# A change to a kernel

A Trainium2 kernel in Tile. Each change is traced through the code before it is run; then its result is given, and at the end why.

## The inputs

From the reference program:

~~~python
kernel_name = 'mk_seq_postln_d2_jaxref_r8_07a1cf'
~~~

The reference program's inputs, by name, type and shape:

~~~text
L0_attn_x: float32 [2, 1024, 128]
L0_attn_mask: bool [256, 256]
L0_attn_Wq: float32 [128, 128]
L0_attn_Wk: float32 [128, 128]
L0_attn_Wv: float32 [128, 128]
L0_attn_Wout: float32 [128, 128]
L0_ffn_wqkv: float32 [2, 128, 1536]
L0_ffn_q_scale: float32 [2, 64]
L0_ffn_k_scale: float32 [2, 64]
L0_ffn_wo: float32 [2, 512, 128]
L0_ffn_ln_g: float32 [2, 128]
L0_ffn_ln_b: float32 [2, 128]
L0_ffn_w1: float32 [2, 128, 682]
L0_ffn_b1: float32 [2, 682]
L0_ffn_w2: float32 [2, 341, 128]
L0_ffn_b2: float32 [2, 128]
L1_attn_Wq: float32 [2, 128, 128]
L1_attn_Wk: float32 [128, 128]
L1_attn_Wv: float32 [128, 128]
L1_attn_Wo: float32 [128, 256]
L1_ffn_gate_w: float32 [128, 8]
L1_ffn_fc_w: float32 [8, 128, 512]
L1_ffn_proj_w: float32 [8, 512, 128]
~~~

## The kernel

This version passes the check below. Parts that the changes do not touch are left out, as marked.

~~~python
from contextlib import ExitStack
import concourse.bass as bass
import concourse.tile as tile
from concourse import mybir
from concourse._compat import with_exitstack
F32 = mybir.dt.float32
AF = mybir.ActivationFunctionType
ALU = mybir.AluOpType
AX = mybir.AxisListType
P = 128
B = 2
T = 1024
D = 128
NBLK = 2
NT = 4
# ... lines 16 to 24 stand in the diff
    blocks = [(b, hf) for hf in range(NBLK) for b in range(B)]
    cp = ctx.enter_context(tc.tile_pool(name="const", bufs=1))
    xp = ctx.enter_context(tc.tile_pool(name="x", bufs=3))
    sp = ctx.enter_context(tc.tile_pool(name="small", bufs=3))
    psum = {}
    def big(name):
        return psum["b"].tile([P, 1024], F32, tag="big", name=name)
    def acc_bank(name):
        return psum["1"].tile([P, 512], F32, tag="acc", name=name)
    def one_bank(name):
        return psum["1"].tile([P, 512], F32, tag="one", name=name)
    cst = cp.tile([P, C_ALL], F32, name="cst")
    nc.sync.dma_start(cst[:, :C_BAND], a["cst"][:, :C_BAND])
    x = {}
    for b, hf in blocks:
        x[b, hf] = xp.tile([P, NT, D], F32, tag=f"x{b}{hf}", name=f"x0_{b}{hf}")
    for hf in range(NBLK):
        nc.sync.dma_start(
            x[0, hf], a["x"][0, hf * 512 : (hf + 1) * 512].rearrange("(t p) d -> p t d", p=P)
        )
    wa = cp.tile([P, 4, D], F32, name="wa")
    for n, w in enumerate(("Wq", "Wk", "Wv", "Wout")):
        nc.scalar.dma_start(wa[:, n, :], a[w])
    for hf in range(NBLK):
        nc.sync.dma_start(
            x[1, hf], a["x"][1, hf * 512 : (hf + 1) * 512].rearrange("(t p) d -> p t d", p=P)
        )
    nc.sync.dma_start(cst[:, C_BAND:], a["cst"][:, C_BAND:])
# ... lines 53 to 69 stand in the diff
        for i in range(n):
# ... lines 71 to 82 stand in the diff
            return psm.tile([P, 1024], F32, tag="mm", bufs=2, name=name)
        def exp_tile(name):
            return psm.tile([P, 512], F32, tag="ee", bufs=3, name=name)
        def acc_tile(name):
            return psm.tile([P, 512], F32, tag="aa", bufs=1, name=name)
        wpad = pool.tile([P, 2, 4, 4, 32], F32, name="wpad")
        nc.gpsimd.memset(wpad, 0.0)
        for n in range(2):
            nc.gpsimd.tensor_copy(
                wpad[:, n, :, :, 0:8].rearrange("p g h d -> p (g h) d"),
                wa[:, n, :].rearrange("p (h d) -> p h d", d=8),
            )
        nms = []
        for n in range(2):
            nm = pool.tile([P, 4, 4, 32], F32, name=f"nm{n}")
            nc.gpsimd.memset(nm, 0.0)
            nms.append(nm)
        vps = []
        for b in range(B):
            vp = pool.tile([P, 8, 16, 32], F32, name=f"vp{b}")
            nc.gpsimd.memset(vp, 1.0)
            vps.append(vp)
        xTs, zs, qks = {}, {}, {}
        def prepare_batch(b):
# ... lines 107 to 109 left out
            nc.scalar.copy(xT[:, :512], ps[:, :512])
            nc.vector.tensor_copy(xT[:, 512:], ps[:, 512:])
            xTs[b] = xT
            zs[b] = pool2.tile([P, 8, D], F32, tag="z", name=f"z{b}")
# ... lines 114 to 125 left out
        def project(u):
            b, g = divmod(u, 4)
            qT = pool2.tile([P, T], F32, tag="qT", name=f"qT{u}", bufs=3)
            kT = pool2.tile([P, T], F32, tag="kT", name=f"kT{u}", bufs=3)
            qks[u] = (qT, kT)
            for hf in range(2):
                for n, o in enumerate((qT, kT)):
                    part = o[:, hf * 512 : (hf + 1) * 512]
                    ps = exp_tile("ps_qk")
                    nc.tensor.matmul(
                        ps, wpad[:, n, g].rearrange("p h d -> p (h d)"),
                        xTs[b][:, hf * 512 : (hf + 1) * 512], start=True, stop=True,
                    )
                    if n == 0:
                        nc.scalar.activation(part, ps, AF.Copy, scale=8.0 ** -0.5)
                    else:
                        nc.scalar.activation(part, ps, AF.Identity, bias=onerow)
                    yield
        mxs = {}
        def max_matmuls(m, h):
            qT, kT = qks[m // 2]
# ... lines 147 to 150 left out
            for j in range(2):
                r = 32 * (2 * pair + j)
                nc.tensor.matmul(
                    s[:, j * 512 : (j + 1) * 512],
                    qT[r : r + 32, qt * P : (qt + 1) * P],
                    kT[r : r + 32, kh * 512 : (kh + 1) * 512],
# ... lines 157 to 168 left out
        def max_shift(m):
            qT, _ = qks[m // 2]
# ... lines 171 to 175 left out
        def exp_matmuls(m, h):
            qT, kT = qks[m // 2]
# ... lines 178 to 181 left out
            for j in range(2):
                head = 2 * (1 - pair) + j
# ... lines 184 to 196 left out
        def values_matmuls(m, kt):
# ... lines 198 to 206 left out
            if kt == 7:
                av = pool2.tile([P, 512], F32, tag="av", name="av")
                nc.scalar.copy(av, accs.pop(m))
                avs[m] = av
        avs = {}
        def values_divide(m):
            b, g = divmod(m // 2, 4)
            qh = m % 2
            av = avs.pop(m)
            ps = acc_tile("ps_av")
            transpose_tiles(ps, lambda i: av[:, i * P : (i + 1) * P], 4)
            psv = ps.rearrange("p (t h d) -> p t h d", t=4, h=4)
            rd = sp.tile([P, 4, 4], F32, tag="rd", name="rd")
            nc.vector.reciprocal(rd, psv[:, :, :, 8])
            nc.vector.tensor_mul(
# ... lines 222 to 224 left out
                psv[:, :, :, 0:8],
                rd.unsqueeze(3).to_broadcast([P, 4, 4, 8]),
            )
        def finish_batch(b):
# ... lines 229 to 231 left out
            nc.scalar.copy(zT[:, :512], ps[:, :512])
# ... lines 233 to 239 left out
            for hf in range(NBLK):
                y = xp.tile([P, NT, D], F32, tag="y", bufs=2, name=f"y{b}{hf}")
                nc.vector.scalar_tensor_tensor(
                    y.rearrange("p t d -> p (t d)"),
                    x[b, hf].rearrange("p t d -> p (t d)"), 2.0,
                    ps[:, hf * 512 : (hf + 1) * 512], ALU.mult, ALU.add,
                )
                xn = xp.tile([P, NT, D], F32, tag=f"x{b}{hf}", name=f"x1_{b}{hf}")
                layernorm(xn, y, NT)
                x[b, hf] = xn
        also = {}
        def at(step, f, *args):
            also.setdefault(step, []).append((f, args))
        UNITS, LATE = 16, 16 + AHEAD
        for m in range(UNITS):
            if m % 8 == 0 and m:
                at(16 * m - 14, prepare_batch, m // 8)
                at(16 * m - 4, prepare_values, m // 8)
            if m % 2 == 0 and m:
                parts = []
                for k in range(4):
                    at(16 * m - 10 + 2 * k, lambda parts=parts, u=m // 2: next(
                        parts[0] if parts else parts.append(project(u)) or parts[0], None))
            at(16 * m + 16, max_row, m)
            at(16 * m + 18, max_shift, m)
            for kt in range(8):
                at(LATE + 16 * m + 2 * kt + 5, values_matmuls, m, kt)
            at(LATE + 16 * m + 20, values_divide, m)
            if m % 8 == 7:
                at(LATE + 16 * m + 22, finish_batch, m // 8)
        prepare_batch(0)
        for _ in project(0):
            pass
        prepare_values(0)
        for t in range(LATE + 16 * UNITS + 24):
# ... lines 275 to 277 left out
            ss = exp_matmuls(me, he) if 0 <= me < UNITS else None
            if s is not None:
                max_reduce(m, h, s)
            if ss is not None:
                exp_apply(me, he, ss)
            for f, args in also.pop(t, ()):
                f(*args)
        assert not also
    HID = 341
    CH = [(0, 128), (128, 128), (256, 85)]
    def load_local(pool, layer):
        w = {}
        for name, shape in (
# ... lines 291 to 297 stand in the diff
            nc.sync.dma_start(w["sc"][:, 0, n, :], row.to_broadcast([P, 64]))
            nc.sync.dma_start(w["sc"][:, 1, n, 0:32], row[:, 32:64].to_broadcast([P, 32]))
            nc.sync.dma_start(w["sc"][:, 1, n, 32:64], row[:, 0:32].to_broadcast([P, 32]))
        nc.sync.dma_start(w["wo"], a["wo"][layer].rearrange("(c p) d -> p c d", p=P))
        nc.sync.dma_start(w["w1"], a["w1"][layer])
        for c, (c0, m) in enumerate(CH):
            nc.sync.dma_start(w["w2"][:m, c, :], a["w2"][layer, c0 : c0 + m, :])
            for n in range(2):
                nc.sync.dma_start(
                    w["b1"][:m, n, c : c + 1],
                    a["b1"][layer, n * HID + c0 : n * HID + c0 + m].unsqueeze(1),
                )
        nc.sync.dma_start(w["b2"], a["b2"][layer : layer + 1, :].to_broadcast([P, D]))
# ... lines 311 to 512 stand in the diff
        for b, hf in blocks:
            xb = x[b, hf]
            ps = one_bank("ps_xTc")
            transpose_tiles(ps, lambda i: xb[:, i, :], NT)
            xT = pool2.tile([P, 512], F32, tag="xTc", name="xTc")
            nc.scalar.copy(xT, ps)
            y = xp.tile([P, NT, D], F32, tag="y", bufs=2, name=f"yc{b}{hf}")
            for i in range(NT):
                t = hf * NT + i
                ps = big("ps_qkv")
                nc.tensor.matmul(
                    ps[:, :512], xT[:, i * P : (i + 1) * P], wc, start=True, stop=True
                )
                nc.scalar.copy(vs[b][:, t, :], ps[:, 384:512])
                q4 = ps[:, :384].rearrange("p (n s d) -> p n s d", n=3, s=2)
                t1 = pool2.tile([P, 3, 2, 64], F32, tag="t1c", name="t1c")
                t2 = pool2.tile([P, 3, 2, 64], F32, tag="t2c", name="t2c")
                nc.vector.tensor_mul(
                    t1.rearrange("p n s d -> p (n s) d"),
                    q4.rearrange("p n s d -> p (n s) d"),
                    cs[:, t, 0, :].unsqueeze(1).to_broadcast([P, 6, 64]),
                )
                nc.vector.tensor_mul(
                    t2.rearrange("p n s d -> p (n s) d"),
                    q4.rearrange("p n s d -> p (n s) d"),
                    cs[:, t, 1, :].unsqueeze(1).to_broadcast([P, 6, 64]),
                )
                rot = pool2.tile([P, 3, 2, 64], F32, tag="rotc", name="rotc")
                nc.gpsimd.tensor_sub(rot[:, :, 0, :], t1[:, :, 0, :], t2[:, :, 1, :])
                nc.gpsimd.tensor_add(rot[:, :, 1, :], t1[:, :, 1, :], t2[:, :, 0, :])
                ps = one_bank("ps_rotc")
                transpose_tiles(ps, lambda n: rot[:, n].rearrange("p s d -> p (s d)"), 3)
                qT = pool2.tile([P, 2, P], F32, tag="qTc", name="qTc")
                nc.scalar.activation(
                    qT.rearrange("p n q -> p (n q)"), ps[:, :256], AF.Copy, scale=float(D) ** -0.5
                )
                nc.vector.tensor_copy(kTs[b][:, t * P : (t + 1) * P], ps[:, 256:384])
                n_k = (t + 1) * P
                pc = pool2.tile([P, 2, T], F32, tag="pc", name="pc")
                sums = sp.tile([P, 2], F32, tag="sumc", name="sumc")
                nmx = sp.tile([P, 2], F32, tag="nmxc", name="nmxc")
                for n in range(2):
                    ps = big("ps_sc")
                    for k0 in range(0, n_k, 512):
                        k1 = min(k0 + 512, n_k)
                        nc.tensor.matmul(
                            ps[:, k0:k1], qT[:, n, :], kTs[b][:, k0:k1], start=True, stop=True
                        )
                    nc.vector.tensor_add(ps[:, n_k - P : n_k], ps[:, n_k - P : n_k], causal)
                    nc.vector.tensor_reduce(
                        nmx[:, n : n + 1], ps[:, :n_k], AX.X, ALU.max, negate=True
                    )
                    nc.scalar.activation(
                        pc[:, n, :n_k], ps[:, :n_k], AF.Exp,
                        bias=nmx[:, n : n + 1], accum_out=sums[:, n : n + 1],
                    )
                nc.vector.reciprocal(sums, sums)
                pT = pool2.tile([P, 8, 2, P], F32, tag="pTc", name="pTc")
                for k0 in range(0, t + 1, 4):
                    k1 = min(k0 + 4, t + 1)
                    ps = big("ps_pTc")
# ... lines 574 to 578 left out
                    copy = nc.scalar.copy if k0 else nc.vector.tensor_copy
                    copy(
                        pT[:, k0:k1].rearrange("p k n q -> p (k n q)"), ps[:, : 256 * (k1 - k0)]
                    )
                ot = acc_bank("ps_oc")
                for kt in range(t + 1):
                    nc.tensor.matmul(
                        ot[:, :256], vs[b][:, kt, :], pT[:, kt].rearrange("p n q -> p (n q)"),
                        start=(kt == 0), stop=(kt == t),
                    )
                oT = pool2.tile([P, 2, P], F32, tag="oTc", name="oTc")
                nc.scalar.copy(oT.rearrange("p n q -> p (n q)"), ot[:, :256])
                ps = one_bank("ps_woc")
                for n in range(2):
                    nc.tensor.matmul(
                        ps[:, n * P : (n + 1) * P], oT[:, n, :], woc[:, n, :],
# ... lines 595 to 605 left out
    def experts(pool2, gate, fc, proj):
        for b, hf in blocks:
            xb = x[b, hf]
# ... lines 609 to 611 left out
            nc.scalar.copy(xT, ps)
            ps = one_bank("ps_gate")
# ... lines 614 to 619 left out
            rev = revidx.unsqueeze(1).to_broadcast([P, NT, 8])
            def wide(v):
                return v.unsqueeze(2).to_broadcast([P, NT, 8])
            def tile8(tag):
                return sp.tile([P, NT, 8], F32, tag=tag, name=tag)
            def tile1(tag):
                return sp.tile([P, NT], F32, tag=tag, name=tag)
            mx = tile1("g_mx")
            nc.vector.reduce_max(mx, lg, axis=AX.X)
            ex = tile8("g_ex")
            nc.vector.tensor_sub(ex, lg, wide(mx))
            nc.scalar.activation(ex, ex, AF.Exp)
            def best(n):
                m = tile1(f"g_m{n}")
                nc.vector.reduce_max(m, ex, axis=AX.X)
# ... lines 635 to 637 left out
                at = tile1(f"g_at{n}")
                nc.vector.reduce_max(at, oh, axis=AX.X)
                nc.vector.tensor_tensor(oh, oh, wide(at), ALU.is_equal)
# ... lines 641 to 648 left out
            nc.vector.reciprocal(m1, m1)
            nc.vector.tensor_mul(won1, won1, wide(m1))
            ps = one_bank("ps_gT")
# ... lines 652 to 654 left out
            nc.scalar.copy(wT, ps[:8, :])
            oT = acc_bank("ps_moe")
            for e in range(8):
                psw = one_bank("ps_we")
                nc.tensor.matmul(
                    psw, cst[:8, C_SEL + e * P : C_SEL + (e + 1) * P], wT, start=True, stop=True
# ... lines 661 to 663 left out
                for f2 in range(2):
                    ps = big("ps_fc")
# ... lines 666 to 671 left out
                    g = pool2.tile([P, 2, 512], F32, tag="gm", name="gm", bufs=3)
                    nc.scalar.activation(g.rearrange("p f n -> p (f n)"), ps, AF.Gelu)
                    nc.vector.tensor_mul(g, g, we.unsqueeze(1).to_broadcast([P, 2, 512]))
                    for f in range(2):
                        first, last = e + f2 + f == 0, e == 7 and f2 + f == 2
                        nc.tensor.matmul(
                            oT, proj[:, e, 2 * f2 + f, :], g[:, f, :], start=first, stop=last
                        )
            oS = pool2.tile([P, 512], F32, tag="oS", name="oS")
            nc.scalar.copy(oS, oT)
            ps = one_bank("ps_om")
            transpose_tiles(ps, lambda i: oS[:, i * P : (i + 1) * P], NT)
            y = xp.tile([P, NT, D], F32, tag="y", bufs=2, name=f"ym{b}{hf}")
            nc.vector.tensor_add(y, ps.rearrange("p (t d) -> p t d", d=D), xb)
            xn = xp.tile([P, NT, D], F32, tag=f"x{b}{hf}", name=f"x4_{b}{hf}")
            layernorm(xn, y, NT)
            x[b, hf] = xn
    def store():
        for b, hf in blocks:
            nc.sync.dma_start(
# ... lines 692 to 698 stand in the diff
    nc.sync.dma_start(wc, a["wc"])
    cs = wl.tile([P, 8, 2, 64], F32, name="cs")
    nc.sync.dma_start(cs, a["cs"].rearrange("(t p) s d -> p t s d", p=P))
    woc = wl.tile([P, 2, D], F32, name="woc")
# ... lines 703 to 708 stand in the diff
        tc.tile_pool(name="psm", bufs=1, space=bass.MemoryType.PSUM) as psm,
# ... lines 710 to 719 stand in the diff
    for e in range(8):
        nc.sync.dma_start(fc[:, e, :], a["fc_w"][e])
        nc.sync.dma_start(proj[:, e], a["proj_w"][e].rearrange("(c p) d -> p c d", p=P))
    with tc.tile_pool(name="c1", bufs=1) as p1, tc.tile_pool(name="c2", bufs=2) as p2:
        second_attention(p1, p2, wc, woc, cs)
    with tc.tile_pool(name="m2", bufs=2) as p2:
        experts(p2, gate, fc, proj)
    store()
def _constants():
    import numpy as np
    f = np.float32
    cst = np.zeros((P, C_ALL), f)
    i = np.arange(P)
# ... lines 733 to 742 stand in the diff
    for e in range(8):
        cst[e, C_SEL + e * P : C_SEL + (e + 1) * P] = 1.0
    t = np.arange(T, dtype=f)
    half = np.arange(0, 64, 2, dtype=f)
    freqs = t[:, None] * (f(1.0) / f(10000.0) ** (half / f(64)))[None]
    base = (half + f(0.4 * 64)) / f(1.4 * 64)
    scale = base[None] ** ((t - f(T // 2)) / f(32))[:, None]
    cos, sin = np.cos(freqs), np.sin(freqs)
    tab = np.zeros((T, 2, 2, 64), f)
    for n, s in enumerate((scale * f(8.0), f(1.0) / scale)):
        tab[:, 0, n, :32] = tab[:, 0, n, 32:] = cos * s
        tab[:, 1, n, 32:] = sin * s
        tab[:, 1, n, :32] = -sin * s
    pos = np.arange(0, D, 2, dtype=f)
    ang = t[:, None] * (f(10000.0) ** (f(-2.0) * pos / f(D)))[None]
    cs = np.stack([np.cos(ang), np.sin(ang)], axis=1).astype(f)
    return {"cst": cst, "tab": tab, "cs": cs}
_PLAIN = {
    "x": "L0_attn_x", "Wq": "L0_attn_Wq", "Wk": "L0_attn_Wk", "Wv": "L0_attn_Wv", "Wout": "L0_attn_Wout",
    "wqkv": "L0_ffn_wqkv", "q_scale": "L0_ffn_q_scale", "k_scale": "L0_ffn_k_scale", "wo": "L0_ffn_wo",
    "ln_g": "L0_ffn_ln_g", "ln_b": "L0_ffn_ln_b", "w1": "L0_ffn_w1", "b1": "L0_ffn_b1",
    "w2": "L0_ffn_w2", "b2": "L0_ffn_b2",
    "gate_w": "L1_ffn_gate_w", "fc_w": "L1_ffn_fc_w", "proj_w": "L1_ffn_proj_w",
}
def kernel(**inputs):
    import numpy as np
    import concourse.bacc as bacc
    from concourse.bass_utils import run_bass_kernel_spmd
    data = {k: np.asarray(inputs[name]) for k, name in _PLAIN.items()}
    even_odd = np.concatenate([np.arange(0, D, 2), np.arange(1, D, 2)])
    wq, wk = np.asarray(inputs["L1_attn_Wq"]), np.asarray(inputs["L1_attn_Wk"])
    data["wc"] = np.concatenate(
        [wq[0].T[:, even_odd], wq[1].T[:, even_odd], wk.T[:, even_odd], np.asarray(inputs["L1_attn_Wv"]).T],
        axis=1,
    )
    data["woc"] = np.asarray(inputs["L1_attn_Wo"]).T
# ... lines 779 to 781 left out
    for k, v in data.items():
        v = np.ascontiguousarray(v)
        arrays[f"in_{k}"] = v
        aps[k] = nc.dram_tensor(f"in_{k}", v.shape, mybir.dt.from_np(v.dtype), kind="ExternalInput").ap()
    out = nc.dram_tensor("out", (B, T, D), F32, kind="ExternalOutput").ap()
# ... lines 787 to 790 left out
~~~

## The check

Each version is built for the chip and then run in the instruction-level simulator with its race detector on. The run must end, and the outputs must be finite and agree with the reference within bounds. A version can fail by a data race, a semaphore race, a deadlock, NaN or inf, wrong values, a read of memory that it has not written, or a refusal by the build. The simulator fills memory that was never written with NaN and refuses most reads of bytes that still belong to an earlier tile. Tile gives a tile its slot at its first write; tiles of one tag take their slots in the order in which the code first writes them, while other ready work may be reordered; a deadlock over slots is found when the kernel is built.

## Change 1, to the kernel above

~~~diff
--- before.py
+++ after.py
@@ -16,9 +16,9 @@
 EPS = 1e-5
 MASKED = -1.0e30
 C_ID, C_SH, C_CARRY, C_BAND, C_BAND0, C_CAUSAL, C_REV, C_ONE, C_SEL = (
-    0, 128, 256, 384, 576, 768, 896, 904, 905,
+    0, 128, 256, 384, 512, 640, 768, 776, 777,
 )
-C_ALL = 905 + 8 * 128
+C_ALL = 777 + 8 * 128
 @with_exitstack
 def transformer_kernel(ctx: ExitStack, tc: tile.TileContext, a, out):
     nc = tc.nc
@@ -53,17 +53,17 @@
     ident = cst[:, C_ID : C_ID + P]
     shift = cst[:, C_SH : C_SH + P]
     carry = cst[:, C_CARRY : C_CARRY + P]
-    band = cst[:, C_BAND : C_BAND + 192]
-    band0 = cst[:, C_BAND0 : C_BAND0 + 192]
+    band = cst[:, C_BAND : C_BAND + P]
+    band0 = cst[:, C_BAND0 : C_BAND0 + P]
     causal = cst[:, C_CAUSAL : C_CAUSAL + P]
     revidx = cst[:, C_REV : C_REV + 8]
     onerow = cst[:, C_ONE : C_ONE + 1]
-    eps = cp.tile([P, 1], F32, name="eps")
-    nc.vector.memset(eps, EPS)
+    neghalf = cp.tile([P, 1], F32, name="neghalf")
+    nc.vector.memset(neghalf, -0.5)
     def transpose_tiles(ps, src, n):
         for i in range(n):
             nc.tensor.transpose(ps[:, i * P : (i + 1) * P], src(i), ident)
-    def layernorm(o, y, n):
+    def norm_factors(y, n):
         st = sp.tile([P, n, 6], F32, tag="ln_st", name="ln_st")
         mv = sp.tile([P, n, 2], F32, tag="ln_mv", name="ln_mv")
         rs = sp.tile([P, n], F32, tag="ln_rs", name="ln_rs")
@@ -71,12 +71,17 @@
             nc.vector.bn_stats(st[:, i, :], y[:, i, :])
         for i in range(n):
             nc.vector.bn_aggr(mv[:, i, :], st[:, i, :])
-        nc.scalar.activation(rs, mv[:, :, 1], AF.Sqrt, bias=eps)
-        nc.vector.reciprocal(rs, rs)
+        nc.gpsimd.tensor_scalar_add(rs, mv[:, :, 1], EPS)
+        nc.gpsimd.tensor_tensor(rs, rs, neghalf.to_broadcast([P, n]), ALU.pow)
+        return mv, rs
+    def norm_apply(o, y, factors, n):
+        mv, rs = factors
         for i in range(n):
             nc.vector.tensor_scalar(
                 o[:, i, :], y[:, i, :], mv[:, i, 0:1], rs[:, i : i + 1], ALU.subtract, ALU.mult
             )
+    def layernorm(o, y, n):
+        norm_apply(o, y, norm_factors(y, n), n)
     AHEAD = 6
     def first_attention(pool, pool2, psm):
         def max_tile(name):
@@ -291,7 +296,7 @@
             ("wqkv", [P, 1536]), ("wo", [P, 4, D]), ("w1", [P, 2 * HID]), ("w2", [P, 3, D]),
             ("b1", [P, 2, 3]), ("b2", [P, D]), ("lng", [P, 1]), ("lnb", [P, 1]), ("sc", [P, 2, 2, 64]),
         ):
-            w[name] = pool.tile(shape, F32, tag=name, name=f"{name}_{layer}")
+            w[name] = pool.tile(shape, F32, tag=f"{name}{layer}", name=f"{name}_{layer}")
         nc.sync.dma_start(w["wqkv"], a["wqkv"][layer])
         for n, s in enumerate(("q_scale", "k_scale")):
             row = a[s][layer : layer + 1, :]
@@ -311,202 +316,300 @@
         nc.sync.dma_start(w["lng"], a["ln_g"][layer].unsqueeze(1))
         nc.sync.dma_start(w["lnb"], a["ln_b"][layer].unsqueeze(1))
         return w
-    def local_layers(pool, pool2, wpool, w, tab):
-        pms = []
-        for n in range(2):
-            pm = pool.tile([P, 8, 256], F32, name=f"pm{n}")
-            nc.gpsimd.memset(pm, 0.0)
-            pms.append(pm)
+    def local_layers(pool, pool2, psl, ws, tab):
+        def double(name):
+            return psl.tile([P, 1024], F32, tag="d", bufs=3, name=name)
+        def single(name):
+            return psl.tile([P, 512], F32, tag="s", bufs=2, name=name)
         x_in = dict(x)
+        tabls = []
         for layer in range(2):
-            if layer:
-                w = load_local(wpool, layer)
-            tabl = pool2.tile([P, 8, 2, 2, 64], F32, tag="tabl", name=f"tabl{layer}", bufs=1)
+            tabl = tab if layer else pool.tile([P, 8, 2, 2, 64], F32, name="tabl0")
             nc.gpsimd.tensor_mul(
                 tabl.rearrange("p t a b d -> p t (a b d)"),
                 tab.rearrange("p t a b d -> p t (a b d)"),
-                w["sc"].rearrange("p a b d -> p (a b d)").unsqueeze(1).to_broadcast([P, 8, 256]),
-            )
-            hTs, kTs, vs, x1s = {}, {}, {}, {}
-            for b, hf in blocks:
-                local_block(pool2, w, tabl, pms, b, hf, hTs, kTs, vs, x1s)
-        for b, hf in blocks:
+                ws[layer]["sc"].rearrange("p a b d -> p (a b d)").unsqueeze(1).to_broadcast([P, 8, 256]),
+            )
+            tabls.append(tabl)
+        vbufs, vhbufs = [], []
+        for n in range(5):
+            v = pool.tile([P, 8, 65], F32, name=f"vb{n}")
+            nc.gpsimd.memset(v[:, :, 64:65], 1.0)
+            vbufs.append(v)
+        for n in range(5):
+            vhbufs.append(pool.tile([P, 8, 65], F32, name=f"vh{n}"))
+        N = 32
+        tiles = [(layer, b, t) for layer in range(2) for t in range(8) for b in range(B)]
+        hTs, x1s, st = {}, {}, [{} for _ in range(N)]
+        def head(layer, b, hf):
+            xb = x[b, hf]
+            hT = pool2.tile([P, 513], F32, tag="hT", name="hT", bufs=4)
+            ps = single("ps_hT")
+            transpose_tiles(ps, lambda i: xb[:, i, :], NT)
+            nc.scalar.copy(hT[0:64, 0:512], ps[0:64, :])
+            nc.vector.tensor_copy(hT[64:128, 1:513], ps[64:128, :])
+            if hf == 0:
+                nc.gpsimd.memset(hT[64:128, 0:1], 0.0)
+            else:
+                nc.gpsimd.tensor_copy(hT[64:128, 0:1], hTs[layer, b, 0][64:128, 512:513])
+            hTs[layer, b, hf] = hT
+            x1s[layer, b, hf] = xp.tile([P, NT, D], F32, tag=f"x{b}{hf}", name=f"xl_{b}{hf}")
+        ffs = {}
+        def ff_shift(layer, b, hf):
+            x1 = x1s[layer, b, hf]
+            sh = single("ps_sh")[:, :256].rearrange("p (t d) -> p t d", d=64)
+            nc.tensor.matmul(sh, shift, x1[:, :, 64:128], start=True, stop=False)
+            nc.tensor.matmul(sh[:, 1:4, :], carry, x1[:, 0:3, 64:128], start=False, stop=(hf == 0))
+            if hf:
+                nc.tensor.matmul(
+                    sh[:, 0, :], carry, x1s[layer, b, 0][:, 3, 64:128], start=False, stop=True
+                )
+            h = pool2.tile([P, NT, D], F32, tag="h", name="h")
+            nc.gpsimd.tensor_copy(h[:, :, 0:64], x1[:, :, 0:64])
+            nc.vector.tensor_copy(h[:, :, 64:128], sh)
+            ffs[layer, b, hf] = {"h": h, "ln": norm_factors(h, NT)}
+        def ff_norm(layer, b, hf):
+            f, w = ffs[layer, b, hf], ws[layer]
+            norm_apply(f["h"], f["h"], f["ln"], NT)
+            ps = single("ps_hn")
+            transpose_tiles(ps, lambda i: f["h"][:, i, :], NT)
+            hnT = pool2.tile([P, 512], F32, tag="hnT", name="hnT")
+            nc.scalar.activation(hnT, ps, AF.Identity, scale=w["lng"], bias=w["lnb"])
+            xb2 = pool2.tile([P, NT, D], F32, tag="xb2", name="xb2")
+            nc.gpsimd.tensor_add(xb2, x1s[layer, b, hf], w["b2"].unsqueeze(1).to_broadcast([P, NT, D]))
+            f["hnT"], f["xb2"], f["mts"] = hnT, xb2, []
+        def ff_in(layer, b, hf, c):
+            f, w = ffs[layer, b, hf], ws[layer]
+            c0, m = CH[c]
+            ps = double("ps_w1")
+            for n in range(2):
+                nc.tensor.matmul(
+                    ps[:m, n * 512 : (n + 1) * 512],
+                    w["w1"][:, n * HID + c0 : n * HID + c0 + m], f["hnT"], start=True, stop=True,
+                )
+            gl = pool2.tile([P, 512], F32, tag="gl", name="gl", bufs=1)
+            nc.scalar.activation(gl[:m], ps[:m, 512:], AF.Gelu, bias=w["b1"][:m, 1, c : c + 1])
+            mt = pool2.tile([P, 512], F32, tag=f"mt{c}", name=f"mt{c}", bufs=1)
+            nc.vector.scalar_tensor_tensor(
+                mt[:m], ps[:m, :512], w["b1"][:m, 0, c : c + 1], gl[:m], ALU.add, ALU.mult
+            )
+            f["mts"].append(mt)
+        def ff_out(layer, b, hf):
+            f, w = ffs.pop((layer, b, hf)), ws[layer]
+            ps = single("ps_w2")
+            for i in range(NT):
+                for c, (c0, m) in enumerate(CH):
+                    nc.tensor.matmul(
+                        ps[:, i * P : (i + 1) * P], f["mts"][c][:m, i * P : (i + 1) * P],
+                        w["w2"][:m, c, :], start=(c == 0), stop=(c == 2),
+                    )
+            x2 = xp.tile([P, NT, D], F32, tag=f"x{b}{hf}", name=f"xf_{b}{hf}")
+            nc.vector.tensor_add(x2, ps.rearrange("p (t d) -> p t d", d=D), f["xb2"])
+            x[b, hf] = x2
+        def last_norm(b, hf):
             y = xp.tile([P, NT, D], F32, tag="y", bufs=2, name=f"yl{b}{hf}")
             nc.gpsimd.tensor_add(y, x[b, hf], x_in[b, hf])
             xn = xp.tile([P, NT, D], F32, tag=f"x{b}{hf}", name=f"x2_{b}{hf}")
             layernorm(xn, y, NT)
             x[b, hf] = xn
-    def local_block(pool2, w, tabl, pms, b, hf, hTs, kTs, vs, x1s):
-        xb = x[b, hf]
-        hT = pool2.tile([P, 513], F32, tag="hT", name="hT", bufs=4)
-        ps = one_bank("ps_hT")
-        transpose_tiles(ps, lambda i: xb[:, i, :], NT)
-        nc.scalar.copy(hT[0:64, 0:512], ps[0:64, :])
-        nc.vector.tensor_copy(hT[64:128, 1:513], ps[64:128, :])
-        if hf == 0:
-            nc.gpsimd.memset(hT[64:128, 0:1], 0.0)
-        else:
-            nc.gpsimd.tensor_copy(hT[64:128, 0:1], hTs[b][64:128, 512:513])
-        hTs[b] = hT
-        ss = sp.tile([P, NT, 16], F32, tag="ss", name="ss")
-        raws = []
-        for i in range(NT):
-            hTi = hT[:, i * P : (i + 1) * P]
-            ps = big("ps_qk2")
-            for n in range(2):
-                nc.tensor.matmul(
-                    ps[:, n * 512 : (n + 1) * 512], hTi, w["wqkv"][:, n * 512 : (n + 1) * 512],
+        def project(n):
+            layer, b, t = tiles[n]
+            s, w = st[n], ws[layer]
+            s["hT"] = hTs[layer, b, t // NT][:, t % NT * P : (t % NT + 1) * P]
+            ps = double("ps_qk2")
+            for k in (1, 0):
+                nc.tensor.matmul(
+                    ps[:, k * 512 : (k + 1) * 512], s["hT"], w["wqkv"][:, k * 512 : (k + 1) * 512],
                     start=True, stop=True,
                 )
-            raw = pool2.tile([P, 1024], F32, tag="raw", name="raw", bufs=6)
-            nc.scalar.copy(raw, ps)
-            sq = pool2.tile([P, 1024], F32, tag="t2", name="sq")
-            nc.gpsimd.tensor_mul(sq, raw, raw)
-            nc.vector.reduce_sum(ss[:, i, :], sq.rearrange("p (h d) -> p h d", d=64), axis=AX.X)
-            raws.append(raw)
-        rn = sp.tile([P, NT, 16], F32, tag="rn", name="rn")
-        nc.scalar.activation(rn, ss, AF.Sqrt)
-        nc.vector.tensor_scalar_max(rn, rn, 1e-12)
-        nc.vector.reciprocal(rn, rn)
-        x1 = xp.tile([P, NT, D], F32, tag=f"x{b}{hf}", name=f"xl_{b}{hf}")
-        for i in range(NT):
-            t = hf * NT + i
-            raw = raws[i]
-            raw3 = raw.rearrange("p (h d) -> p h d", d=64)
-            nc.vector.tensor_mul(raw3, raw3, rn[:, i, :].unsqueeze(2).to_broadcast([P, 16, 64]))
-            raw4 = raw.rearrange("p (n h d) -> p n h d", n=2, d=64)
-            t2 = pool2.tile([P, 2, 8, 64], F32, tag="t2", name="t2")
+            s["raw"] = pool2.tile([P, 1024], F32, tag="raw", name="raw", bufs=2)
+            s["t1"] = pool2.tile([P, 2, 8, 64], F32, tag="t1", name="t1", bufs=3)
+            for k in (1, 0):
+                nc.scalar.copy(s["raw"][:, k * 512 : (k + 1) * 512], ps[:, k * 512 : (k + 1) * 512])
+            for k in (1, 0):
+                nc.vector.tensor_mul(
+                    s["t1"][:, k], ps[:, k * 512 : (k + 1) * 512].rearrange("p (h d) -> p h d", d=64),
+                    tabls[layer][:, t, 0, k, :].unsqueeze(1).to_broadcast([P, 8, 64]),
+                )
+            s["sq"] = pool2.tile([P, 1024], F32, tag="sq", name="sq", bufs=1)
+            nc.scalar.activation(s["sq"], s["raw"], AF.Square)
+            s["t2"] = pool2.tile([P, 2, 8, 64], F32, tag="t2", name="t2", bufs=2)
+            raw4 = s["raw"].rearrange("p (n h d) -> p n h d", n=2, d=64)
             for lo, hi in ((0, 32), (32, 0)):
                 nc.gpsimd.tensor_mul(
-                    t2[:, :, :, lo : lo + 32],
+                    s["t2"][:, :, :, lo : lo + 32],
                     raw4[:, :, :, hi : hi + 32],
-                    tabl[:, t, 1, :, lo : lo + 32].unsqueeze(2).to_broadcast([P, 2, 8, 32]),
-                )
-            t1 = pool2.tile([P, 2, 8, 64], F32, tag="t1", name="t1")
-            nc.vector.tensor_mul(
-                t1, raw4, tabl[:, t, 0, :, :].unsqueeze(2).to_broadcast([P, 2, 8, 64])
-            )
-            rot = t1.rearrange("p n h d -> p (n h d)")
-            nc.vector.tensor_add(rot, rot, t2.rearrange("p n h d -> p (n h d)"))
-            ps = big("ps_rot")
-            transpose_tiles(ps, lambda j: rot[:, j * P : (j + 1) * P], 8)
-            qT = pool2.tile([P, 4, P], F32, tag="qT2", name="qT2")
-            nc.scalar.copy(qT.rearrange("p c q -> p (c q)"), ps[:, :512])
-            kT = pool2.tile([P, 4, 192], F32, tag="kT2", name="kT2", bufs=4)
-            nc.vector.tensor_copy(
-                kT[:, :, 64:192], ps[:, 512:].rearrange("p (c k) -> p c k", c=4)
-            )
-            if t == 0:
+                    tabls[layer][:, t, 1, :, lo : lo + 32].unsqueeze(2).to_broadcast([P, 2, 8, 32]),
+                )
+        def project_v(n):
+            layer, b, t = tiles[n]
+            s = st[n]
+            ps = single("ps_v2")
+            nc.tensor.matmul(ps, s["hT"], ws[layer]["wqkv"][:, 1024:1536], start=True, stop=True)
+            s["v"], s["vh"] = vbufs[n % 5], vhbufs[n % 5]
+            s["v_ps"] = ps
+        def keep_v(n):
+            layer, b, t = tiles[n]
+            s = st[n]
+            nc.scalar.copy(s["v"][:, :, 0:64], s.pop("v_ps").rearrange("p (h d) -> p h d", d=64))
+            if t:
+                nc.sync.dma_start(s["vh"][0:64], st[n - 2]["v"][64:128])
+            else:
+                nc.gpsimd.memset(s["vh"][0:64], 0.0)
+            nc.sync.dma_start(s["vh"][64:128], s["v"][0:64])
+        def rotate(n):
+            s = st[n]
+            rn = s["rn"] = pool2.tile([P, 16], F32, tag="rn", name="rn", bufs=4)
+            nc.vector.reduce_sum(rn, s.pop("sq").rearrange("p (h d) -> p h d", d=64), axis=AX.X)
+            nc.gpsimd.tensor_scalar_max(rn, rn, 1e-24)
+            nc.gpsimd.tensor_tensor(rn, rn, neghalf.to_broadcast([P, 16]), ALU.pow)
+        def rotate_sum(n):
+            s = st[n]
+            rot = s["rot"] = s["t1"].rearrange("p n h d -> p (n h d)")
+            nc.vector.tensor_add(rot, rot, s.pop("t2").rearrange("p n h d -> p (n h d)"))
+        def scale_k(n):
+            s = st[n]
+            k = s["t1"][:, 1]
+            nc.gpsimd.tensor_mul(k, k, s["rn"][:, 8:16].unsqueeze(2).to_broadcast([P, 8, 64]))
+        def transpose_qk(n):
+            layer, b, t = tiles[n]
+            s = st[n]
+            ps = double("ps_rot")
+            transpose_tiles(ps, lambda j: s["rot"][:, j * P : (j + 1) * P], 8)
+            s["qT"] = pool2.tile([P, 4, P], F32, tag="qT2", name="qT2", bufs=1)
+            kT = s["kT"] = pool2.tile([P, 4, 192], F32, tag="kT2", name="kT2", bufs=4)
+            nc.scalar.copy(kT[:, :, 64:192], ps[:, 512:].rearrange("p (c k) -> p c k", c=4))
+            nc.scalar.copy(s["qT"].rearrange("p c q -> p (c q)"), ps[:, :512])
+            if t:
+                nc.gpsimd.tensor_copy(kT[:, :, 0:64], st[n - 2]["kT"][:, :, 128:192])
+            else:
                 nc.gpsimd.memset(kT[:, :, 0:64], 0.0)
-            else:
-                nc.gpsimd.tensor_copy(kT[:, :, 0:64], kTs[b][:, :, 128:192])
-            kTs[b] = kT
-            pm = pms[t % 2]
-            for q4 in range(2):
-                ps = big("ps_sim")
-                psv = ps.rearrange("p (n k) -> p n k", k=256)
-                for pl in range(2):
+        def scores(n):
+            layer, b, t = tiles[n]
+            s = st[n]
+            ps = double("ps_sim")
+            psv = ps.rearrange("p (r c k) -> p r c k", r=2, k=P)
+            for c in range(4):
+                for win in range(2):
                     for r in range(2):
                         nc.tensor.matmul(
-                            psv[:, r * 2 + pl, 0:192],
-                            qT[64 * r : 64 * r + 64, 2 * q4 + pl, :],
-                            kT[64 * r : 64 * r + 64, 2 * q4 + pl, :],
+                            psv[64 * win : 64 * win + 64, r, c, :],
+                            s["qT"][64 * r : 64 * r + 64, c, 64 * win : 64 * win + 64],
+                            s["kT"][64 * r : 64 * r + 64, c, 64 * win : 64 * win + P],
                             start=True, stop=True,
                         )
+            pm = s["pm"] = pool2.tile([P, 8, P], F32, tag="pm", name="pm", bufs=2)
+            for r in range(2):
                 nc.vector.tensor_add(
-                    pm[:, q4 * 4 : q4 * 4 + 4, 64:256],
-                    psv[:, :, 0:192],
-                    (band0 if t == 0 else band).unsqueeze(1).to_broadcast([P, 4, 192]),
-                )
-            nmx = sp.tile([P, 8], F32, tag="nmx", name="nmx")
-            nc.vector.tensor_reduce(nmx, pm[:, :, 64:256], AX.X, ALU.max, negate=True)
-            sums = sp.tile([P, 8], F32, tag="sums", name="sums")
-            for n in range(8):
+                    pm[:, 4 * r : 4 * r + 4, :], psv[:, r],
+                    (band0 if t == 0 else band).unsqueeze(1).to_broadcast([P, 4, P]),
+                )
+            nb = s["nb"] = pool2.tile([P, 8], F32, tag="nb", name="nb", bufs=2)
+            nc.vector.tensor_reduce(nb, pm, AX.X, ALU.max)
+            nb3 = nb.rearrange("p (r c) -> p r c", r=2)
+            nc.vector.scalar_tensor_tensor(
+                nb3, nb3, -1.0, s["rn"][:, 0:8].rearrange("p (c r) -> p r c", r=2), ALU.mult, ALU.mult
+            )
+        def exps(n):
+            s = st[n]
+            for k in range(8):
+                head = 2 * (k % 4) + k // 4
                 nc.scalar.activation(
-                    pm[:, n, 64:256], pm[:, n, 64:256], AF.Exp,
-                    bias=nmx[:, n : n + 1], accum_out=sums[:, n : n + 1],
-                )
-            nc.vector.reciprocal(sums, sums)
-            nc.gpsimd.tensor_mul(
-                pm[:, :, 64:256], pm[:, :, 64:256], sums.unsqueeze(2).to_broadcast([P, 8, 192])
-            )
-            ps = one_bank("ps_v2")
-            nc.tensor.matmul(ps, hT[:, i * P : (i + 1) * P], w["wqkv"][:, 1024:1536], start=True, stop=True)
-            v = pool2.tile([P, 512], F32, tag="v", name="v", bufs=5)
-            nc.vector.tensor_copy(v, ps)
-            vs[b, t] = v
-            pts = []
-            for own in range(2) if t else (1,):
-                ps = big("ps_pT")
-                transpose_tiles(ps, lambda n: pm[:, n, own * P : (own + 1) * P], 8)
-                pT = pool2.tile([P, 8, P], F32, tag=f"pT{own}", name=f"pT{own}")
-                pf = pT.rearrange("p n q -> p (n q)")
-                nc.scalar.copy(pf[:, :512], ps[:, :512])
-                nc.vector.tensor_copy(pf[:, 512:], ps[:, 512:])
-                pts.append((pT, vs[b, t - 1 + own]))
-            ot = acc_bank("ps_o").rearrange("p (c q) -> p c q", c=4)
-            for n in range(8):
-                q4, r, pl = n // 4, n // 2 % 2, n % 2
-                c = 2 * q4 + pl
-                head = 2 * c + r
-                for m, (pT, v) in enumerate(pts):
-                    nc.tensor.matmul(
-                        ot[64 * r : 64 * r + 64, c, :],
-                        v[:, head * 64 : (head + 1) * 64],
-                        pT[:, n, :],
-                        start=(m == 0), stop=(m == len(pts) - 1),
-                    )
-            oT = pool2.tile([P, 4, P], F32, tag="oT", name="oT")
-            nc.scalar.copy(oT, ot)
-            ps = one_bank("ps_wo")
+                    s["pm"][:, k, :], s["pm"][:, k, :], AF.Exp,
+                    scale=s["rn"][:, head : head + 1], bias=s["nb"][:, k : k + 1],
+                )
+        def transpose_p(n):
+            s = st[n]
+            ps = double("ps_pT")
+            transpose_tiles(ps, lambda k: s["pm"][:, k, :], 8)
+            pT = s["pT"] = pool2.tile([P, 8, P], F32, tag="pT", name="pT", bufs=1)
+            nc.scalar.copy(pT.rearrange("p n q -> p (n q)"), ps)
+        def outputs(n):
+            s = st[n]
+            ps = s["po"] = double("ps_o")
+            for r in range(2):
+                for c in range(4):
+                    for win in range(2):
+                        nc.tensor.matmul(
+                            ps[64 * win : 64 * win + 64, r * 512 + c * 65 : r * 512 + (c + 1) * 65],
+                            s["pT"][:, 4 * r + c, 64 * win : 64 * win + 64],
+                            s["v" if win else "vh"][:, 2 * c + r, :],
+                            start=True, stop=True,
+                        )
+        def divide(n):
+            s = st[n]
+            po = s.pop("po").rearrange("p (r x) -> p r x", r=2)[:, :, :260].rearrange(
+                "p r (c d) -> p r c d", d=65
+            )
+            rs = sp.tile([P, 2, 4], F32, tag="rs", name="rs", bufs=4)
+            nc.vector.reciprocal(rs, po[:, :, :, 64])
+            o = s["o"] = pool2.tile([P, 4, 2, 64], F32, tag="o", name="o", bufs=2)
+            nc.vector.tensor_mul(
+                o.rearrange("p c r d -> p r c d"), po[:, :, :, 0:64],
+                rs.unsqueeze(3).to_broadcast([P, 2, 4, 64]),
+            )
+        def transpose_o(n):
+            s = st[n]
+            ps = single("ps_oT")
+            transpose_tiles(ps, lambda c: s["o"][:, c].rearrange("p r d -> p (r d)"), 4)
+            oT = s["oT"] = pool2.tile([P, 4, P], F32, tag="oT", name="oT", bufs=1)
+            nc.scalar.copy(oT.rearrange("p c q -> p (c q)"), ps)
+        def add_out(n):
+            layer, b, t = tiles[n]
+            s = st[n]
+            ps = single("ps_wo")
             for c in range(4):
                 nc.tensor.matmul(
-                    ps[:, :D], oT[:, c, :], w["wo"][:, c, :], start=(c == 0), stop=(c == 3)
-                )
-            nc.vector.tensor_add(x1[:, i, :], ps[:, :D], xb[:, i, :])
-        x1s[b, hf] = x1
-        sh = one_bank("ps_sh")[:, :256].rearrange("p (t d) -> p t d", d=64)
-        nc.tensor.matmul(sh, shift, x1[:, :, 64:128], start=True, stop=False)
-        nc.tensor.matmul(sh[:, 1:4, :], carry, x1[:, 0:3, 64:128], start=False, stop=(hf == 0))
-        if hf:
-            nc.tensor.matmul(
-                sh[:, 0, :], carry, x1s[b, hf - 1][:, 3, 64:128], start=False, stop=True
-            )
-        h = pool2.tile([P, NT, D], F32, tag="h", name="h")
-        nc.gpsimd.tensor_copy(h[:, :, 0:64], x1[:, :, 0:64])
-        nc.vector.tensor_copy(h[:, :, 64:128], sh)
-        layernorm(h, h, NT)
-        ps = one_bank("ps_hn")
-        transpose_tiles(ps, lambda i: h[:, i, :], NT)
-        hnT = pool2.tile([P, 512], F32, tag="hnT", name="hnT", bufs=1)
-        nc.vector.tensor_scalar(hnT, ps, w["lng"], w["lnb"], ALU.mult, ALU.add)
-        xb2 = pool2.tile([P, NT, D], F32, tag="xb2", name="xb2", bufs=1)
-        nc.gpsimd.tensor_add(xb2, x1, w["b2"].unsqueeze(1).to_broadcast([P, NT, D]))
-        mts = []
-        for c, (c0, m) in enumerate(CH):
-            ps = big("ps_w1")
-            for n in range(2):
-                nc.tensor.matmul(
-                    ps[:m, n * 512 : (n + 1) * 512],
-                    w["w1"][:, n * HID + c0 : n * HID + c0 + m], hnT, start=True, stop=True,
-                )
-            gl = pool2.tile([P, 512], F32, tag="gl", name="gl")
-            nc.scalar.activation(gl[:m], ps[:m, 512:], AF.Gelu, bias=w["b1"][:m, 1, c : c + 1])
-            mt = pool2.tile([P, 512], F32, tag=f"mt{c}", name=f"mt{c}", bufs=1)
-            nc.vector.scalar_tensor_tensor(
-                mt[:m], ps[:m, :512], w["b1"][:m, 0, c : c + 1], gl[:m], ALU.add, ALU.mult
-            )
-            mts.append(mt)
-        ps = one_bank("ps_w2")
-        for i in range(NT):
-            for c, (c0, m) in enumerate(CH):
-                nc.tensor.matmul(
-                    ps[:, i * P : (i + 1) * P], mts[c][:m, i * P : (i + 1) * P], w["w2"][:m, c, :],
-                    start=(c == 0), stop=(c == 2),
-                )
-        x2 = xp.tile([P, NT, D], F32, tag=f"x{b}{hf}", name=f"xf_{b}{hf}")
-        nc.vector.tensor_add(x2, ps.rearrange("p (t d) -> p t d", d=D), xb2)
-        x[b, hf] = x2
+                    ps[:, :D], s["oT"][:, c, :], ws[layer]["wo"][:, c, :], start=(c == 0), stop=(c == 3)
+                )
+            s["wo_ps"] = ps
+        def add_x(n):
+            layer, b, t = tiles[n]
+            nc.vector.tensor_add(
+                x1s[layer, b, t // NT][:, t % NT, :], st[n].pop("wo_ps")[:, :D],
+                x[b, t // NT][:, t % NT, :],
+            )
+        more = {}
+        def at(step, f, *args):
+            more.setdefault(step, []).append((f, args))
+        for layer in range(2):
+            for hf in range(2):
+                for b in range(B):
+                    last = 16 * layer + 8 * hf + 6 + b
+                    at(last + 5, ff_shift, layer, b, hf)
+                    at(last + 6, ff_norm, layer, b, hf)
+                    for c in range(3):
+                        at(last + 7, ff_in, layer, b, hf, c)
+                    at(last + 8, ff_out, layer, b, hf)
+                    if layer == 0:
+                        at(last + 9, head, 1, b, hf)
+                    else:
+                        at(last + 9, last_norm, b, hf)
+        for hf in range(NBLK):
+            for b in range(B):
+                head(0, b, hf)
+        def run(f, n):
+            if 0 <= n < N:
+                f(n)
+        for step in range(N + 9):
+            run(scale_k, step - 1)
+            run(transpose_qk, step - 2)
+            run(transpose_p, step - 3)
+            run(project, step)
+            run(scores, step - 2)
+            run(transpose_o, step - 4)
+            run(outputs, step - 3)
+            run(exps, step - 2)
+            run(rotate, step)
+            run(project_v, step)
+            run(divide, step - 3)
+            run(add_out, step - 4)
+            run(rotate_sum, step)
+            run(add_x, step - 4)
+            run(keep_v, step)
+            for f, args in more.pop(step, ()):
+                f(*args)
+        assert not more
     def second_attention(pool, pool2, wc, woc, cs):
         kTs = {b: pool.tile([P, T], F32, name=f"kTc{b}") for b in range(B)}
         vs = {b: pool.tile([P, 8, D], F32, name=f"vc{b}") for b in range(B)}
@@ -692,7 +795,7 @@
                 out[b, hf * 512 : (hf + 1) * 512].rearrange("(t p) d -> p t d", p=P), x[b, hf]
             )
     wl = ctx.enter_context(tc.tile_pool(name="wl", bufs=1))
-    w0 = load_local(wl, 0)
+    ws = [load_local(wl, 0)]
     tab = wl.tile([P, 8, 2, 2, 64], F32, name="tab")
     nc.sync.dma_start(tab, a["tab"].rearrange("(t p) a b d -> p t a b d", p=P))
     wc = wl.tile([P, 512], F32, name="wc")
@@ -703,6 +806,7 @@
     nc.sync.dma_start(woc, a["woc"].rearrange("(n p) d -> p n d", p=P))
     gate = wl.tile([P, 8], F32, name="gate")
     nc.sync.dma_start(gate, a["gate_w"])
+    ws.append(load_local(wl, 1))
     ordered = {mybir.EngineType.PE, mybir.EngineType.Activation, mybir.EngineType.DVE}
     with (
         tc.tile_pool(name="a1", bufs=1) as p1, tc.tile_pool(name="a2", bufs=2) as p2,
@@ -710,10 +814,14 @@
         tc.manual_schedule(engines=ordered),
     ):
         first_attention(p1, p2, psm)
+    with (
+        tc.tile_pool(name="l1", bufs=1) as p1, tc.tile_pool(name="l2", bufs=1) as p2,
+        tc.tile_pool(name="psl", bufs=1, space=bass.MemoryType.PSUM) as psl,
+        tc.manual_schedule(engines=ordered | {mybir.EngineType.Pool}),
+    ):
+        local_layers(p1, p2, psl, ws, tab)
     psum["b"] = ctx.enter_context(tc.tile_pool(name="psb", bufs=3, space=bass.MemoryType.PSUM))
     psum["1"] = ctx.enter_context(tc.tile_pool(name="ps1", bufs=1, space=bass.MemoryType.PSUM))
-    with tc.tile_pool(name="l1", bufs=1) as p1, tc.tile_pool(name="l2", bufs=2) as p2:
-        local_layers(p1, p2, wl, w0, tab)
     we = ctx.enter_context(tc.tile_pool(name="we", bufs=1))
     fc = we.tile([P, 8, 512], F32, name="fc")
     proj = we.tile([P, 8, 4, D], F32, name="proj")
@@ -733,10 +841,12 @@
     cst[:, C_ID : C_ID + P] = np.eye(P, dtype=f)
     cst[i[:-1], C_SH + i[1:]] = 1.0
     cst[P - 1, C_CARRY] = 1.0
-    c = np.arange(192)
-    in_band = (c[None] >= i[:, None]) & (c[None] <= i[:, None] + 64)
-    cst[:, C_BAND : C_BAND + 192] = np.where(in_band, f(0), f(MASKED))
-    cst[:, C_BAND0 : C_BAND0 + 192] = np.where(in_band & (c[None] >= 64), f(0), f(MASKED))
+    c, q = np.arange(P), i % 64
+    in_band = (c[None] >= q[:, None]) & (c[None] <= q[:, None] + 64)
+    cst[:, C_BAND : C_BAND + P] = np.where(in_band, f(0), f(MASKED))
+    cst[:, C_BAND0 : C_BAND0 + P] = np.where(
+        in_band & ((c[None] >= 64) | (i[:, None] >= 64)), f(0), f(MASKED)
+    )
     cst[:, C_CAUSAL : C_CAUSAL + P] = np.where(i[None] <= i[:, None], f(0), f(MASKED))
     cst[:, C_REV : C_REV + 8] = 8 - np.arange(8)
     cst[:, C_ONE] = i % 32 == 8
~~~

### Trace

1. Hunks in order.
- Constants: band and band0 shrink to 128 columns; `C_ALL` = 1801.
- Helpers: `eps` is replaced by `neghalf`; `layernorm` is split into `norm_factors` (Pool add and Pool `pow`) and `norm_apply`.
- `load_local`: one tag per layer.
- `local_layers`: rewritten as a 41-step software pipeline over 32 tiles. PSUM tags are "d" (3 slots of 2 banks) and "s" (2 slots of 1 bank). SBUF tags include hT, raw, t1, t2, sq, rn, qT2, kT2, pm, pT, o, oT, h, hnT, xb2, gl and mt0-2, plus fixed vb/vh tiles.
- Tail: both weight sets are loaded early. Pools l1, l2 (`bufs=1`) and psl are opened under `manual_schedule` for PE, Activation, DVE and also Pool. psb/ps1 open afterwards.
- `_constants`: band tables per 64-query window.

2. Constants. Offsets are 384, +128=512, +128=640, +128=768, +8=776, +1=777, and 777+1024=1801. The first DMA still ends at 384. In the old band, query i sees c in [i, i+64]. With c'=c-64*win and q=i%64 this becomes [q, q+64], at most 127. Win 0 of tile 0 needs c'>=64, while rows i>=64 see everything in their band. This matches `in_band & ((c>=64)|(i>=64))`.

3. PSUM banks. psl: 3*2+2*1=8 banks. Later, psb 6 plus ps1 2 is also 8, after psl has closed. In `scores`, row tile 0 (r=0) writes bank 0 of the pair and row tile 64 writes bank 1, so two row tiles never share a bank. The Trainium skill's PSUM page says that different row tiles may not access the same PSUM bank at the same time. In `outputs`, K=128 uses all the rows; column tiles at 0 and 64 write disjoint partitions, and 4*65=260 columns fit in a bank.

4. SBUF in the local phase, in bytes per partition. l1: 8192+5*2080+5*2080=28992. l2: hT 8208, h/hnT/xb2 6144, gl 2048, mt 6144, raw 8192, t1 12288, sq 4096, t2 8192, qT2 2048, kT2 12288, pm 8192, pT 4096, o 4096, oT 2048, in all 88080, plus small tiles. Outside: wl about 43440, x and y 28672, cst 7204, wa 2048. The sum is near 198.5 kB before small tiles, against about 208 KiB. It fits.

5. Does the deferred normalisation keep the values? The k half is multiplied by `rn[:, 8:16]`. The q factor enters as `scale=s["rn"][:, head]`, with `bias` = -max*rn. Since rn>0, the maximum commutes with it. k=4r+c gives head 2c+r, as `head = 2 * (k % 4) + k // 4` says, and "(c r) -> p r c" for nb agrees. The floor 1e-24 to the power -0.5 equals the old 1/1e-12. Column 64 of v holds ones, so `po[..., 64]` is the row sum. Closed.

6. Values for the windows. vh = previous tile's v[64:128] over own v[0:64], which is win 0's key range; v itself is win 1's. n-2 is the same b at t-1. At t=0 the upper half of vh is memset. v(n) is rewritten at step n+5, after `outputs(n)` at step n+3 and the DMA at n+2. The table for layer 1 is scaled in place only after tabl0 has read it. Closed.

7. All four compute engines run in code order, so a slot is safe only if its earlier holder's last reader stands before the new first write, or does not depend on what follows that write. Tag "d": A (transpose_qk), B (transpose_p), C (project) and D (scores) each have their readers directly after them. E (outputs) is read by `divide` before another "d" is written. Tag "s": ps_v2 and ps_wo are live together, two slots; both are read before `more` runs. qT2, pT, oT and sq each have one slot, and their readers finish before the next write. kT2(n) is last read at step n+4 and needed again at n+6. Closed.

8. hT has four slots. The fifth first write is `head(1,0,0)` at step 6+9=15, and the old tile's last readers are `project(6)` and `project_v(6)` at step 6. `project(16)` reads the new tile at step 16. Closed.

9. x tags have three slots. Layer 1's xl(b,0) is first written by `add_x(16+b)` at step 20+b. The holders are x_in, xf0 and xl0, and xl0(b,0) is last read by `ff_shift(0,b,1)` at step 14+b+5=19+b. It is tight but ordered. xf1(b,0) at 30+b needs xf0's last read, at 26+b. In `last_norm`, the `y` add releases x_in and xf1 before xn is written. Closed.

10. The feed-forward tags in l2: h, hnT and xb2 carry no `bufs`, so each has one slot from `tile_pool(name="l2", bufs=1)`. For layer 0, hf 0: last=6 for b=0 and 7 for b=1.
- step 11: ff_shift(b0)
- step 12: ff_norm(b0), ff_shift(b1)
- step 13: ff_in(b0) three times, ff_norm(b1)
- step 14: ff_out(b0), ff_in(b1) three times
h: b0's transposes in ff_norm precede b1's write at step 12. hnT: b0's reads in ff_in precede b1's write at step 13. mt0-2: ff_out(b0) precedes ff_in(b1) at step 14. All three are ordered.

11. Is xb2 ordered too? It is written by `nc.gpsimd.tensor_add(xb2, x1s[layer, b, hf], ...)` in ff_norm and read by `nc.vector.tensor_add(x2, ..., f["xb2"])` in ff_out. b0's tile is written at step 12 and read at step 14. b1's tile is first written at step 13. With one slot, Pool's step-13 write must wait for DVE's step-14 read.

12. Can DVE reach that read while Pool stands there? Pool is in `ordered | {mybir.EngineType.Pool}`, so its step-14 work stays behind the blocked add. In step 14, `transpose_qk(12)` has Pool copy `kT[:, :, 0:64]` from tile 10. PE's `scores(12)` reads those columns for win 0. PE must run it before the `ps_w2` matmuls of ff_out(b0), and DVE's x2 add needs those. DVE also has `rotate_sum(14)` ahead of that add, and it needs t2 from Pool's step-14 multiplies. The chain closes: Pool xb2(b1) -> DVE x2(b0) -> PE ps_w2 -> PE scores(12) -> Pool kT copy -> Pool xb2(b1). No other slot exists, and reordering is off on each engine involved.

13. Remaining places. Pool reads no PSUM tile in the new code: its inputs are mv, rn, x1, raw, t1, t2 and kT. The Trainium skill does not say whether GpSimd takes `ALU.pow` in tensor_tensor, a small build risk.

14. Weighing. Arithmetic, bands, banks and space hold. The single xb2 slot is needed by b=1 one step before b=0 gives it up, and the manual order of Pool, PE and DVE turns this into a cycle on every schedule, first at step 13. The forecast is a slot deadlock, found when the kernel is built.

Verdict before the run: it deadlocks (chance of passing: 4 in 100).

### Result

The version deadlocked.

~~~text
DeadlockException: Deadlock detected!
Tile xb2_5489 (needed by I-5490, InstTensorTensor from kernel.py::379) is waiting for a slot of tag 'xb2' (without tag= or offset=, a tile's tag is its name) of pool 'l2' (bufs=1); all of that tag's slots are held by xb2_5321.
If the tiles on a line above must be live at the same time, raise bufs= for their tag or give some of them another tag.
  line 897, in kernel: with tile.TileContext(nc) as tc:
~~~

## Trying a fix

Steps 11 and 12 found this fault: the add at I-5490 is the Pool write of b=1's xb2_5489, and xb2_5321 is b=0's tile in the only slot of pool 'l2'. A repair must give b=1 its own slot while `ff_out` of b=0 is still pending.

~~~diff
--- before.py
+++ after.py
@@ -376,5 +376,5 @@
             hnT = pool2.tile([P, 512], F32, tag="hnT", name="hnT")
             nc.scalar.activation(hnT, ps, AF.Identity, scale=w["lng"], bias=w["lnb"])
-            xb2 = pool2.tile([P, NT, D], F32, tag="xb2", name="xb2")
+            xb2 = pool2.tile([P, NT, D], F32, tag="xb2", name="xb2", bufs=2)
             nc.gpsimd.tensor_add(xb2, x1s[layer, b, hf], w["b2"].unsqueeze(1).to_broadcast([P, NT, D]))
             f["hnT"], f["xb2"], f["mts"] = hnT, xb2, []
~~~

With two slots, b=1 writes at step 13 without waiting for step 14, and the third tile comes at step 20, after both reads at steps 14 and 15. The single slots of h, hnT and mt0-2 wait only on reads earlier in code. The cost is 2048 bytes per partition, about 204.5 kB in all with small tiles, under about 212,800. Pool's `ALU.pow` and the values remain unproven by this run, a modest risk. Chance of passing: 87 in 100.

The patched version passed the check.

The run confirms that a second `xb2` slot cures the deadlock and that the outputs agree with the reference; the patched version was not run on a chip. It adds no order and gives up no overlap, only 2048 bytes per partition. "the only slot of pool 'l2'" is false: that is the only slot of tag `xb2`, and `l2` holds slots for other tags. "A repair must give b=1 its own slot" is too strict: moving the `xb2` add into `ff_out`, ahead of the `x2` add, would also make the wait point backwards; that version was not run. The printed code shows no other place that needs mending.

## Why change 1 failed

The deciding rule comes from the message and the code together: a new tile waits until a slot of its tag is released, and the engines listed in `manual_schedule` keep code order. Before the change `xb2` also had one slot, but `local_block` finished each block's `x2` add before the next block's `xb2` write in the code, so that wait only pointed backwards.

On a chip. The build stops while the instructions are being ordered, so no program exists and nothing reaches a chip.

The trace in hindsight. The forecast was right, and steps 11 and 12, which decide the case, recount correctly.

Step 13 is false in "its inputs are mv, rn, x1, raw, t1, t2 and kT": Pool also reads `hT`, `x`, `x_in`, `tab`, `tabl0`, `rs`, `w["b2"]`, `w["sc"]` and `neghalf`, and it only writes `t2`, which DVE reads in `rotate_sum`. None of these is in PSUM, so its conclusion stands.

The doubt about Pool `ALU.pow` is settled for the check by the patched version, which keeps it, builds and passes. Step 9's x-slot count holds (read 19+b, new write 20+b). The trace named no second fault, and the run showed none.

To carry over. When a software pipeline is placed under `manual_schedule`, compare each tag's slots with the tiles live between first write and last read in step order. Where a new write comes before the old tile's reader, follow back that reader, its inputs and the work ahead of each on its ordered engine, and look for work queued behind the blocked write.
